# A change to a kernel

A Trainium2 kernel in raw Bass. Each change is traced through the code before it is run; then its result is given, and at the end why.

## The inputs

From the reference program:

~~~python
kernel_name = 'mk_gnn_resnorm_d1_gnn_r64_bde240'
_drawn_inputs = setup_inputs
def setup_inputs(seed: int=0):
    np.random.seed(seed)
    _w = jnp.asarray
    def _rec_inputs():
        import jax
        import jax.numpy as jnp
        _gk = jax.random.key(seed)
        x = -0.0005121 + 1.001 * jax.random.normal(jax.random.fold_in(_gk, 1), (100000, 64), jnp.float32)
        src = jax.random.randint(jax.random.fold_in(_gk, 2), (50000,), 0, 100000, jnp.int32)
        dst = jax.random.randint(jax.random.fold_in(_gk, 3), (50000,), 0, 100000, jnp.int32)
        _o = jnp.argsort(dst, stable=True)
        src = src[_o]
        dst = dst[_o]
        edge_attr_64 = -9.77346e-05 + 0.999888 * jax.random.normal(jax.random.fold_in(_gk, 12), (50000, 64), jnp.float32)
        return (x, src, dst, edge_attr_64)
    x, src, dst, edge_attr_64 = _rec_inputs()
    def _L0_gnn_setup():
        import jax, jax.numpy as jnp
        import numpy as np
        N_NODES = 50000
        N_EDGES = 12500
        D = 64
        H = 128
        key = jax.random.key(seed)
        ks = jax.random.split(key, 8)
        s = 0.05
        return {'nodes': jax.random.normal(ks[0], (N_NODES, D), jnp.float32), 'edges': jax.random.normal(ks[1], (N_EDGES, D), jnp.float32), 'We1': jax.random.normal(ks[2], (3 * D, H), jnp.float32) * s, 'be1': jnp.zeros((H,), jnp.float32), 'We2': jax.random.normal(ks[3], (H, D), jnp.float32) * s, 'be2': jnp.zeros((D,), jnp.float32), 'Wn1': jax.random.normal(ks[4], (2 * D, H), jnp.float32) * s, 'bn1': jnp.zeros((H,), jnp.float32), 'Wn2': jax.random.normal(ks[5], (H, D), jnp.float32) * s, 'bn2': jnp.zeros((D,), jnp.float32), 'senders': jax.random.randint(ks[6], (N_EDGES,), 0, N_NODES, jnp.int32), 'receivers': jax.random.randint(ks[7], (N_EDGES,), 0, N_NODES, jnp.int32)}
    _L0_gnn_all = _L0_gnn_setup()
    _L0_gnn_in = {k: v for k, v in _L0_gnn_all.items() if k in ('We1', 'be1', 'We2', 'be2', 'Wn1', 'bn1', 'Wn2', 'bn2')}
    del _L0_gnn_all
    return {'x': x, 'src': src, 'dst': dst, 'edge_attr_64': edge_attr_64, 'L0_gnn_We1': _L0_gnn_in['We1'], 'L0_gnn_be1': _L0_gnn_in['be1'], 'L0_gnn_We2': _L0_gnn_in['We2'], 'L0_gnn_be2': _L0_gnn_in['be2'], 'L0_gnn_Wn1': _L0_gnn_in['Wn1'], 'L0_gnn_bn1': _L0_gnn_in['bn1'], 'L0_gnn_Wn2': _L0_gnn_in['Wn2'], 'L0_gnn_bn2': _L0_gnn_in['bn2']}
def setup_inputs(seed=0):
    import zlib
    import numpy as np
    out = dict(_drawn_inputs(seed))
    spreads = {'L0_gnn_be1': (0.0, 0.8),
     'L0_gnn_be2': (0.0, 0.646),
     'L0_gnn_bn1': (0.0, 0.1),
     'L0_gnn_bn2': (0.0, 0.1)}
    factors = {'edge_attr_64': 3.648}
    for name, (base, spread) in spreads.items():
        noise = np.random.default_rng([zlib.crc32(name.encode()), seed]).standard_normal(out[name].shape)
        drawn = base * np.exp(spread * noise) if base else spread * noise
        out[name] = jnp.asarray(drawn.astype(out[name].dtype))
    for name, factor in factors.items():
        out[name] = (out[name] * factor).astype(out[name].dtype)
    return out
~~~

## The kernel

This version passes the check below. Parts that the changes do not touch are left out, as marked.

~~~python
from contextlib import ExitStack
import concourse.bass as bass
from concourse import mybir
P = 128
F32 = mybir.dt.float32
F32R = mybir.dt.float32r
BF16 = mybir.dt.bfloat16
AX_X = mybir.AxisListType.X
I32 = mybir.dt.int32
ALU = mybir.AluOpType
ACT = mybir.ActivationFunctionType
U = 4
GROUP = U * P
EPS = 1e-5
def gnn_resnorm(nc, x, src, dst, edges, we1, be1, we2, be2, wn1, bn1, wn2, bn2, out):
# ... lines 16 to 22 stand in the diff
    NTAIL = (N - (NG - 1) * GROUP) // U
    assert D == 64 and H == P and EG % 2 == 0 and NG % 2 == 0
    assert (EG - 1) * GROUP + ETAIL * U == E and (NG - 1) * GROUP + NTAIL * U == N
    EPAIRS, NPAIRS = EG // 2, NG // 2
# ... lines 27 to 34 left out
    BLOCK_EDGES = P
    HALF = 2 * GROUP
    BLOCKS = HALF // P
# ... lines 38 to 44 left out
    assert EROWS * ECOLS == E and N <= PLAN * PLAN * P and NPAIRS == EG and E + P <= EG * GROUP
    starts = nc.dram_tensor("starts", [PLAN, PLAN], I32, kind="Internal").ap()
# ... lines 47 to 56 stand in the diff
    PADP = (EG * GROUP - E) // U
    with ExitStack() as ctx:
        def sb(name, shape, dt=F32):
            return ctx.enter_context(nc.sbuf_tensor(name, shape, dt))
        def ps(name, shape):
            return ctx.enter_context(nc.psum_tensor(name, shape, F32))
        def sem(name):
            return ctx.enter_context(nc.semaphore(name))
        zeros = sb("zeros", [P, ZCOLS])
        ident = sb("ident", [P, P])
        earlier = sb("earlier", [P, P])
        spare = sb("spare", [P, 1])
        before = sb("before", [PLAN, PLAN])
# ... lines 70 to 91 left out
        we1_er = sb("we1_er", [P, H])
        we1_es = sb("we1_es", [P, H])
# ... lines 94 to 104 stand in the diff
        id_rows_f = sb("id_rows_f", [IDS, 2, GROUP])
# ... lines 106 to 123 left out
        ehid = sb("ehid", [P, 2, U * P])
        rec = sb("rec", [P, 2, U, REC])
        recin = sb("recin", [P, 2, U, REC])
        same = sb("same", [P, 2, P])
        same_earlier = sb("same_earlier", [P, P])
        n_earlier = sb("n_earlier", [P, 2])
# ... lines 130 to 149 stand in the diff
        meanvar = sb("meanvar", [P, 2 * U, 2])
# ... lines 151 to 154 left out
        ps_s = ps("ps_s", [P, 512])
        ps_eh = ps("ps_eh", [P, U * P])
        ps_msg = ps("ps_msg", [P, 512])
        ps_node = ps("ps_node", [P, U * P])
# ... lines 159 to 168 stand in the diff
        s_const2 = sem("s_const2")
# ... lines 170 to 186 left out
        pad_made = sem("pad_made")
        pad_out = sem("pad_out")
# ... lines 189 to 196 stand in the diff
        first_ids_in = sem("first_ids_in")
# ... lines 198 to 235 left out
        x_in = [sem(f"x_in{i}") for i in range(2)]
        res_out = [sem(f"res_out{i}") for i in range(2)]
        n_turned = sem("n_turned")
        node_copied = sem("node_copied")
        n_hidden = sem("n_hidden")
        n_relu = sem("n_relu")
        n_new = sem("n_new")
        n_added = sem("n_added")
# ... lines 244 to 247 left out
        n_rstd = sem("n_rstd")
# ... lines 249 to 255 stand in the diff
            with eng.Fori(begin + 1, end - 1) as i:
                step(i)
            step(end - 1)
        def is_first(i):
            return isinstance(i, int) and i == 0
# ... lines 261 to 267 stand in the diff
            return isinstance(i, int) and 2 * i + s == EG - 1
        def cols(t, n):
            return t.rearrange("p (u r) -> p u r", u=U)[:, :, 0:n]
        def choose(eng, fast, general_path):
            eng.wait_ge(plan_ready, 1)
# ... lines 273 to 279 left out
        def fast_pairs(eng, step, ahead=0, behind=0):
# ... lines 281 to 288 left out
        def has_half(i, s, off=0):
            return not isinstance(i, int) or 0 <= 2 * i + s - LAG + off < NPAIRS
        def half_is(i, s, h):
            return isinstance(i, int) and 2 * i + s - LAG == h
        def is_last(h):
            return isinstance(h, int) and h == NPAIRS - 1
        def rows_of_half(t, h):
            return t[bass.ds(h * HALF, HALF), :].rearrange("(w p u) d -> p w (u d)", w=2, u=U)
        def load_rows_of_half(eng, t, h, tile, slot, s_done):
            if is_last(h):
                for w, n in ((0, P), (1, NTAIL)):
                    eng.dma_start(tile[0:n, 2 * slot + w, :], rows(t, 2 * h + w, n, D)).then_inc(s_done, 16)
            else:
                eng.dma_start(tile[:, 2 * slot:2 * slot + 2, :], rows_of_half(t, h)).then_inc(s_done, 16)
        def tile_rows(t, g):
            return t[bass.ds(g * GROUP, GROUP), :].rearrange("(u p) d -> p u d", u=U)
        def last_tile_rows(t):
            first = (EG - 1) * GROUP
            return (t[first:first + TFULL * P, :].rearrange("(u p) d -> p u d", p=P),
                    t[first + TFULL * P:E, :])
        def store_rec(eng, i, s):
            g = 2 * i + s
            n = eparts(i, s)
            eng.wait_ge(dst_noted, g + 1)
            eng.wait_ge(rec_made, g + 1)
            if is_tail(i, s):
                full, rest = last_tile_rows(messages)
                eng.dma_start(full, rec[:, s, 0:TFULL, :]).then_inc(rec_out[s], 16)
                eng.dma_start(rest, rec[0:TREST, s, TFULL, :]).then_inc(rec_out[s], 16)
                return
            if by_tile(i, s):
                eng.dma_start(tile_rows(messages, g), rec[:, s, :, :]).then_inc(rec_out[s], 16)
# ... lines 321 to 324 left out
        def _(sp):
# ... lines 326 to 329 left out
                             dst.rearrange("(p e) -> p e", e=ECOLS)[1:EROWS, 0:1]).then_inc(plan_in, 16)
# ... lines 331 to 340 stand in the diff
            sp.dma_start(messages[E:EG * GROUP, :].rearrange("(p u) d -> p u d", u=U), no_message[:, :, :])\
# ... lines 342 to 358 left out
            def fast():
                def first_edges(h):
                    _, first = nc.values_load_multi_w_load_instructions(
                        starts_row[0:1, bass.ds(h * BLOCKS, BLOCKS)], engines=[mybir.EngineType.SP],
# ... lines 363 to 378 stand in the diff
                        min_val=0, max_val=N - XWIN, skip_runtime_bounds_check_because="they are kept under it")
                    if not (isinstance(i, int) and i == EARLY):
                        sp.wait_ge(xhigh_made, i - EARLY)
                        sp.wait_ge(xlow_made, i - EARLY)
                        sp.sem_inc(sp_passed, 1)
# ... lines 384 to 387 left out
                def load_places(i):
                    if not (isinstance(i, int) and i == EARLY):
                        sp.wait_ge(pick_made, i - EARLY)
                    sp.dma_start(rel_b[:, :], rels[bass.ds(i, 1), :].to_broadcast([P, GROUP])).then_inc(rel_in, 16)
# ... lines 392 to 397 left out
                def step(i):
                    for s in range(2):
                        h = 2 * i + s - LAG
                        load_next = has_half(i, s, 1) and not half_is(i, s, -1)
                        if load_next:
                            first = first_edges(h + 1)
                        if s == 0 and not (isinstance(i, int) and i > EPAIRS + 1):
                            sp.wait_ge(rec_out[1], 16 * (i - 1) + 16 * (isinstance(i, int) and i == EPAIRS + 1))
                            sp.sem_inc(sp_passed, 1)
                        elif s == 1 and not (isinstance(i, int) and i > EPAIRS):
                            sp.wait_ge(rec_out[0], 16 * i)
                            sp.sem_inc(sp_passed, 1)
# ... lines 410 to 419 left out
            def general_path():
# ... lines 421 to 430 left out
                def load_rec(i):
                    for s in range(2):
# ... lines 433 to 437 left out
                        sp.dma_start(recin[0:n, s, :, :].rearrange("p u d -> p (u d)"), rows(messages, g, n, REC))\
                          .then_inc(rec_in[s], 16)
                pairs(sp, 0, EPAIRS, load_rec)
                sp.wait_ge(scattered, 16 * U * EG)
# ... lines 442 to 451 stand in the diff
                with sp.Fori(0, NPAIRS // 2 - 2) as i:
                    for s in range(2):
                        load_nodes(i + 1, s)
                for s in range(2):
                    load_nodes(NPAIRS // 2 - 1, s)
            choose(sp, fast, general_path)
        @block.gpsimd
        def _(pool):
# ... lines 460 to 466 stand in the diff
                .then_inc(plan_iota, 1)
            pool.iota(place_i[:, :], pattern=[[1, U], [U, P // U]], base=0, channel_multiplier=0).then_inc(plan_iota, 1)
# ... lines 469 to 475 stand in the diff
                               base=0, pattern=[[-1, P]], channel_multiplier=1).then_inc(s_const2, 1)
# ... lines 477 to 479 left out
            def gather_group(i, s, receivers):
# ... lines 481 to 484 left out
                pool.sem_inc(pool_passed, 1)
# ... lines 486 to 511 left out
            def general_path():
# ... lines 513 to 518 left out
                pool.wait_ge(s_zeroed, 16 * ZPARTS)
                def scatter(i):
                    for s in range(2):
                        n = eparts(i, s)
                        for u in range(U):
# ... lines 524 to 528 left out
                            pool.sem_inc(pool_passed, 1)
# ... lines 530 to 537 left out
        def _(pe):
            def plan_count(c):
                pe.wait_ge(plan_onehots, 2 * c + 2)
                for e in range(c * ECOLS // PLAN_PARTS, (c + 1) * ECOLS // PLAN_PARTS):
                    mm = pe.matmul(ps_under, is_hi[:, e, :], under_lo[:, e, :],
                                   start=(e == 0), stop=(e == ECOLS - 1))
                mm.then_inc(plan_counted, 1)
            def plan_sum():
# ... lines 546 to 550 left out
                for c in range(3):
                    mm = pe.matmul(ps_faults, faults[:, c:c + 1], ones[:, :], start=(c == 0), stop=(c == 2))
                mm.then_inc(faults_summed, 1)
            pe.wait_ge(s_const2, 3)
            pe.wait_ge(ids_moved, 3)
            for e in range(2):
                for u in range(U):
                    t = pe.transpose(ps_ends[e][:, u * IDS:(u + 1) * IDS],
                                     id_rows_f[:, e, :].rearrange("g (p u) -> g u p", u=U)[:, u, :],
# ... lines 560 to 565 stand in the diff
                pe.wait_ge(edges_in[s], 16 * i + 16 + 16 * is_tail(i, s))
                pe.wait_ge(gathered[s], 2 * U * 16 * (i + 1))
                if not (is_first(i) and s == 0):
# ... lines 569 to 601 left out
            def hide_edges(i, s):
# ... lines 603 to 613 left out
                for v in range(2):
                    for h in range(2):
                        mm = pe.matmul(eh_half(h)[:, v * P:(v + 1) * P], we1_ss[h * D:(h + 1) * D, :],
                                       sender_t[h * D:(h + 1) * D, s, v * P:(v + 1) * P],
                                       start=False, stop=(v == 1))
                mm.then_inc(e_hidden, 1)
            def message_edges(i, s):
                g = 2 * i + s
                n = P
                pe.wait_ge(e_relu, g + 1)
# ... lines 624 to 643 stand in the diff
                    pe.wait_ge(n_added, h)
                for u in range(U):
                    mm = pe.matmul(ps_new[:, (w * U + u) * D:(w * U + u + 1) * D],
                                   nhid[:, w, u * P:(u + 1) * P], wn2_sb[:, :], start=True, stop=True)
                mm.then_inc(n_new, 1)
# ... lines 649 to 660 left out
            plan_sum()
# ... lines 662 to 682 stand in the diff
                        first = half_is(i, s, 0)
                        edges_too, nodes_too = has_edges(i), has_half(i, s)
                        if edges_too and s == 0:
                            turn_edges(i, s)
                        elif edges_too:
                            if isinstance(i, int) and i == EARLY:
                                pe.wait_ge(rr_low, 1)
                            pick_receivers(i)
                            turn_senders(i)
# ... lines 692 to 709 stand in the diff
                def edge_groups(i):
# ... lines 711 to 713 left out
                def sum_group(i):
                    for s in range(2):
                        n = eparts(i, s)
                        pe.wait_ge(rec_in[s], 16 * i + 16)
                        for u in range(U):
                            k = U * (2 * i + s) + u
# ... lines 720 to 745 stand in the diff
            choose(pe, fast, general_path)
        @block.scalar
        def _(act):
            def stage_ids(g, s, use, before=None):
                if not is_first(use):
                    act.wait_ge(gathered[s], 2 * U * 16 * use if before is None else before)
# ... lines 752 to 770 left out
            def copy_edges(i, s):
# ... lines 772 to 775 left out
                act.activation(sender_t[:, s, :], ps_s[:, 0:2 * P], ACT.Copy).then_inc(s_copied, 1)
                act.activation(edge_recv_t[:, s, :], ps_er[:, :], ACT.Copy).then_inc(er_copied, 1)
            def copy_picked(i):
# ... lines 779 to 781 left out
                act.activation(recv_t[:, :], ps_s[:, :], ACT.Copy).then_inc(s_copied, 1)
                act.activation(edge_recv_t[:, 1, :], ps_er[:, :], ACT.Copy).then_inc(er_copied, 1)
            def relu_edges(i, s, picked=False):
# ... lines 785 to 788 left out
                if picked:
                    act.activation(ehid[:, s, :], ps_eh[:, :], ACT.Relu, bias=be1_c[:, 0:1]).then_inc(e_relu, 1)
# ... lines 791 to 802 left out
            def edge_groups(i):
                for s in range(2):
                    copy_edges(i, s)
                    relu_edges(i, s)
# ... lines 807 to 817 stand in the diff
                    act.wait_ge(n_new, q - 1)
                act.activation(nhid[:, w, :], ps_nh2[w][:, :], ACT.Relu, bias=bn1_c[:, 0:1]).then_inc(n_relu, 1)
            def store_half(h, slot):
                if is_last(h):
                    for w, n in ((0, P), (1, NTAIL)):
                        act.wait_ge(n_normed, h + w + 1)
                        act.dma_start(rows(out, 2 * h + w, n, D), res[0:n, 2 * slot + w, :]).then_inc(res_out[slot], 16)
                else:
                    act.wait_ge(n_normed, h + 1)
                    act.dma_start(rows_of_half(out, h), res[:, 2 * slot:2 * slot + 2, :]).then_inc(res_out[slot], 16)
            def root_nodes(h, first):
                act.wait_ge(n_aggr, h + 1)
                if not first:
                    act.wait_ge(n_rstd, h)
                act.activation(std[:, :], meanvar[:, :, 1], ACT.Sqrt, bias=eps[:, 0:1]).then_inc(n_std, 1)
            for e, t in enumerate((src, dst)):
# ... lines 834 to 840 stand in the diff
# ... lines 841 to 844 left out
            for e, t in enumerate((dst, src)):
# ... lines 846 to 850 left out
                act.dma_start(id_rows[EPAIRS - 1:EPAIRS, e, :],
                              t[(EG - 2) * GROUP:(EG - 1) * GROUP].rearrange("(g r) -> g r", g=1))\
                   .then_inc(more_ids_in, 16)
                act.dma_start(id_rows[IDS - 1:IDS, e, 0:ETAIL * U],
# ... lines 855 to 871 stand in the diff
                        act.wait_ge(e_turned, 2 * i)
                    act.activation(xparts[:, :, :, 0:D], xwin[:, :, :, :], ACT.Copy).then_inc(xhigh_made, 1)
                act.activation(we1_rr_hi[:, :], we1_rr[:, :], ACT.Copy).then_inc(rr_high, 1)
                halve_receivers(EARLY)
                def step(i):
                    for s in range(2):
                        h = 2 * i + s - LAG
                        first = half_is(i, s, 0)
                        edges_too, nodes_too = has_edges(i), has_half(i, s)
                        if edges_too and s == 0:
                            copy_edges(i, s)
# ... lines 883 to 889 stand in the diff
                            store_rec(act, i - 1, 1)
                        if edges_too:
# ... lines 892 to 903 stand in the diff
                        if has_half(i, s, -2):
# ... lines 905 to 912 left out
            def general_path():
# ... lines 914 to 917 left out
                def sum_group(i):
                    for s in range(2):
                        n = eparts(i, s)
                        for u in range(U):
# ... lines 922 to 925 left out
                            act.activation(summed[0:n, u % 2, :], ps_sum[0:n, :], ACT.Copy).then_inc(sum_copied, 1)
                pairs(act, 0, EPAIRS, sum_group)
                def node_halves(i):
# ... lines 929 to 936 stand in the diff
                        store_half(h, s)
                pairs(act, 0, NPAIRS // 2, node_halves)
            choose(act, fast, general_path)
            act.wait_ge(res_out[0], 16 * (NPAIRS // 2))
            act.wait_ge(res_out[1], 16 * (NPAIRS // 2) + 16)
        @block.vector
        def _(dve):
# ... lines 944 to 946 left out
            dve.memset(no_message[:, :, :], 0.0).then_inc(plan_step, 1)
# ... lines 948 to 954 stand in the diff
            dve.tensor_copy(half_base[:, :], half_base_i[:, :]).then_inc(base_moved, 1)
# ... lines 956 to 969 left out
            def plan_onehot(c):
# ... lines 971 to 975 left out
                dve.tensor_tensor(under_lo[:, e, :], lo16[:, e].unsqueeze(2).to_broadcast([EROWS, n, PLAN + 1]),
                                  count_to[:, :].unsqueeze(1).to_broadcast([EROWS, n, PLAN + 1]), ALU.is_lt)\
                   .then_inc(plan_onehots, 1)
# ... lines 979 to 991 stand in the diff
# ... lines 992 to 1010 left out
            dve.tensor_scalar(tile_base[ODD:IDS, :], natural[:, :, 0], N - XWIN, None, ALU.min).then_inc(rels_made, 1)
# ... lines 1012 to 1021 left out
# ... lines 1022 to 1027 stand in the diff
            note_receivers(1, 0)
# ... lines 1029 to 1033 left out
            dve.tensor_tensor(over[:, 0, :], under[:, 1:PLAN + 1], under[:, 0:PLAN], ALU.subtract).then_inc(plan_step, 1)
            dve.wait_ge(plan_summed, 1)
            dve.tensor_copy(starts_sb[:, :], ps_starts).then_inc(starts_made, 1)
            dve.tensor_tensor(over[:, 1, :], ps_starts, limit[:, :], ALU.subtract).then_inc(plan_step, 1)
# ... lines 1038 to 1049 left out
            def add_nodes(h, slot, first):
                by_row = y[:, :, :].rearrange("p w (u d) -> p (w u) d", u=U)
                dve.wait_ge(n_new, 2 * h + 2)
# ... lines 1053 to 1059 stand in the diff
                dve.wait_ge(n_biased, h + 1)
# ... lines 1061 to 1066 left out
                dve.sem_inc(dve_passed, 1)
# ... lines 1068 to 1070 left out
            def norm_nodes(h, slot, use):
                by_row = y[:, :, :].rearrange("p w (u d) -> p (w u) d", u=U)
                result = res[:, 2 * slot:2 * slot + 2, :].rearrange("p w (u d) -> p (w u) d", u=U)
                if not is_first(use):
                    dve.wait_ge(res_out[slot], 16 * use)
# ... lines 1076 to 1089 left out
            def fast():
                def make_onehots(h, slot, use):
# ... lines 1092 to 1099 stand in the diff
                       .then_inc(base_moved, 1)
# ... lines 1101 to 1113 stand in the diff
                        dve.wait_ge(e_turned, 2 * i)
# ... lines 1115 to 1122 left out
                dve.tensor_tensor(we1_rr_lo[:, :], we1_rr[:, :], we1_rr_hi[:, :], ALU.subtract).then_inc(rr_low, 1)
# ... lines 1124 to 1126 left out
                def step(i):
                    for s in range(2):
# ... lines 1129 to 1131 left out
                        if has_half(i, s, -1):
# ... lines 1133 to 1139 stand in the diff
                            make_picks(i + 1)
                        if has_half(i, s, -1):
# ... lines 1142 to 1145 left out
            def general_path():
                dve.memset(zeros[:, :], 0.0).then_inc(zeros_made, 1)
                pairs(dve, 2, EPAIRS, edge_groups)
                def sum_group(i):
                    for s in range(2):
                        n = eparts(i, s)
                        for u in range(U):
                            k = U * (2 * i + s) + u
# ... lines 1154 to 1160 stand in the diff
                            if began2:
                                dve.wait_ge(sum_made, k - 1)
                            dve.tensor_scalar(same[0:n, b, 0:n], ps_ids[0:n, 0:n], receiver, None, ALU.is_equal)\
# ... lines 1164 to 1181 left out
                            dve.scalar_tensor_tensor(out=row_id[0:n, b:b + 1], in0=to_spare[0:n, b:b + 1],
                                                     scalar=is_later[0:n, b:b + 1], in1=receiver,
                                                     op0=ALU.mult, op1=ALU.add).then_inc(row_made, 1)
# ... lines 1185 to 1209 left out
~~~

## The check

Each version is built for the chip and then run in the instruction-level simulator with its race detector on. The run must end, and the outputs must be finite and agree with the reference within bounds. A version can fail by a data race, a semaphore race, a deadlock, NaN or inf, wrong values, a read of memory that it has not written, or a refusal by the build. The simulator fills memory that was never written with NaN and refuses most reads of bytes that still belong to an earlier tile.

## Change 1, to the kernel above

~~~diff
--- before.py
+++ after.py
@@ -16,7 +16,7 @@
     N, D = x.shape
     E = src.shape[0]
     H = we1.shape[1]
-    REC = D + 2
+    REC = H + 2
     EG = -(-E // GROUP)
     ETAIL = (E - (EG - 1) * GROUP) // U
     NG = -(-N // GROUP)
@@ -47,10 +47,10 @@
     messages = nc.dram_tensor("messages", [EG * GROUP, REC], F32, kind="Internal").ap()
     bases = nc.dram_tensor("bases", [EPAIRS, U], I32, kind="Internal").ap()
     rels = nc.dram_tensor("rels", [EPAIRS, GROUP], F32, kind="Internal").ap()
-    sums = nc.dram_tensor("sums", [N + P, D], F32, kind="Internal").ap()
-    ZPARTS = 12
-    ZCOLS = (N + P) * D // P // ZPARTS
-    assert ZCOLS * P * ZPARTS == (N + P) * D
+    sums = nc.dram_tensor("sums", [N + P, H], F32, kind="Internal").ap()
+    ZPARTS = 24
+    ZCOLS = (N + P) * H // P // ZPARTS
+    assert ZCOLS * P * ZPARTS == (N + P) * H
     sums_flat = sums.rearrange("n d -> (n d)").rearrange("(p z c) -> p z c", p=P, z=ZPARTS)
     def rows(t, g, n, width):
         return t[bass.ds(g * GROUP, n * U), :].rearrange("(p u) d -> p (u d)", u=U)
@@ -94,11 +94,15 @@
         we1_rr = sb("we1_rr", [P, H])
         we1_ss = sb("we1_ss", [P, H])
         we2_sb = sb("we2_sb", [P, D])
-        wn1_sb = sb("wn1_sb", [P, H])
+        we2_t = sb("we2_t", [D, P])
+        we2n = sb("we2n", [P, H])
+        be2_c = sb("be2_c", [D, 1])
+        be2n_b = sb("be2n_b", [P, H])
+        wn1_a = sb("wn1_a", [D, H])
+        wn1_xx = sb("wn1_xx", [P, H])
         wn2_sb = sb("wn2_sb", [P, D])
         be1_c = sb("be1_c", [P, 1])
         bn1_c = sb("bn1_c", [P, 1])
-        be2_b = sb("be2_b", [P, D])
         bn2_b = sb("bn2_b", [P, D])
         end_ids = sb("end_ids", [P, EG, 2, U], I32)
         id_rows = sb("id_rows", [IDS, 2, GROUP], I32)
@@ -130,20 +134,18 @@
         is_later = sb("is_later", [P, 2])
         to_spare = sb("to_spare", [P, 2])
         row_id = sb("row_id", [P, 2], I32)
-        summed = sb("summed", [P, 2, D])
+        summed = sb("summed", [P, 2, H])
         windows = sb("windows", [P, 2, BLOCKS, REC])
-        windows_hi = sb("windows_hi", [P, 2, BLOCKS, D], F32R)
-        windows_lo = sb("windows_lo", [P, 2, BLOCKS, D], F32R)
         place = sb("place", [P, P])
         place_i = sb("place_i", [P, P], I32)
         half_base = sb("half_base", [P, BLOCKS])
         half_base_i = sb("half_base_i", [P, BLOCKS], I32)
         in_block = sb("in_block", [P, 2, BLOCKS])
-        onehot = sb("onehot", [P, 2, BLOCKS, P], F32R)
+        onehot = sb("onehot", [P, 2, BLOCKS, P])
         no_message = sb("no_message", [PADP, U, REC])
-        xt = sb("xt", [P, 4, (U + 1) * D])
-        aggt = sb("aggt", [P, 4, U * D])
-        node_t = sb("node_t", [P, 2, U * P])
+        xt = sb("xt", [P, 4, U * D])
+        aggt = sb("aggt", [P, 4, U * H])
+        node_t = sb("node_t", [P, U * P])
         nhid = sb("nhid", [P, 2, U * P])
         y = sb("y", [P, 2, U * D])
         stats = sb("stats", [P, 2 * U, 6])
@@ -159,10 +161,11 @@
         ps_nh2 = [ps(f"ps_nh{i}", [P, U * P]) for i in range(2)]
         ps_new = ps("ps_new", [P, 512])
         ps_ids = ps_s[:, 0:P]
-        ps_sum = ps_msg[:, 0:D]
+        ps_sum = ps_msg[:, 0:H]
         ps_ends = (ps_nh2[1], ps_new)
         ps_under = ps_node[0:PLAN, 0:PLAN + 1]
         ps_starts = ps_nh2[0][0:PLAN, 0:PLAN]
+        ps_we2_t, ps_we2n, ps_be2n = ps_eh[0:D, 0:P], ps_eh[:, P:2 * P], ps_eh[:, 2 * P:3 * P]
         ps_faults = ps_nh2[1][0:1, 0:1]
         s_weights = sem("s_weights")
         s_const = sem("s_const")
@@ -189,8 +192,10 @@
         windows_in = [sem(f"windows_in{i}") for i in range(2)]
         placed = sem("placed")
         base_moved = sem("base_moved")
-        high_made = sem("high_made")
-        low_made = sem("low_made")
+        we2_turned = sem("we2_turned")
+        we2_copied = sem("we2_copied")
+        we2_joined = sem("we2_joined")
+        we2_ready = sem("we2_ready")
         onehot_made = sem("onehot_made")
         ids_padded = sem("ids_padded")
         ids_staged = sem("ids_staged")
@@ -249,7 +254,7 @@
         sp_passed = sem("sp_passed")
         n_centered = sem("n_centered")
         n_normed = sem("n_normed")
-        NWEIGHTS = 14
+        NWEIGHTS = 16
         block = ctx.enter_context(nc.Block())
         def pairs(eng, begin, end, step):
             step(begin)
@@ -261,7 +266,7 @@
         def eparts(i, s):
             return ETAIL if isinstance(i, int) and 2 * i + s == EG - 1 else P
         def eh_half(h):
-            return ps_msg[:, 2 * P:4 * P] if h else ps_eh[:, 0:2 * P]
+            return ps_s[:, 2 * P:4 * P] if h else ps_eh[:, 0:2 * P]
         def by_tile(i, s):
             return s == 1 and not (isinstance(i, int) and i < EARLY)
         def is_tail(i, s):
@@ -331,10 +336,11 @@
             for w, a in ((we1_er[:, :], we1[0:2 * D, :]), (we1_es[0:D, :], we1[0:D, :]),
                          (we1_es[D:2 * D, :], we1[2 * D:3 * D, :]), (we1_rr[0:D, :], we1[D:2 * D, :]),
                          (we1_rr[D:2 * D, :], we1[D:2 * D, :]), (we1_ss[0:D, :], we1[2 * D:3 * D, :]),
-                         (we1_ss[D:2 * D, :], we1[2 * D:3 * D, :]), (we2_sb[:, :], we2), (wn1_sb[:, :], wn1),
+                         (we1_ss[D:2 * D, :], we1[2 * D:3 * D, :]), (we2_sb[:, :], we2), (wn1_a[:, :], wn1[0:D, :]),
+                         (wn1_xx[0:D, :], wn1[D:2 * D, :]), (wn1_xx[D:2 * D, :], wn1[D:2 * D, :]),
                          (wn2_sb[:, :], wn2), (be1_c[:, :], be1.rearrange("(h o) -> h o", o=1)),
                          (bn1_c[:, :], bn1.rearrange("(h o) -> h o", o=1)),
-                         (be2_b[:, :], be2.rearrange("(a d) -> a d", a=1).to_broadcast([P, D])),
+                         (be2_c[:, :], be2.rearrange("(d o) -> d o", o=1)),
                          (bn2_b[:, :], bn2.rearrange("(a d) -> a d", a=1).to_broadcast([P, D]))):
                 sp.dma_start(w, a).then_inc(s_weights, 16)
             sp.wait_ge(pad_made, 1)
@@ -363,16 +369,17 @@
                         min_val=0, max_val=E, skip_runtime_bounds_check_because="they are counts of some of E edges")
                     return first
                 def load_windows(h, first, slot, reused):
-                    if reused:
-                        sp.wait_ge(low_made, h - 1)
-                        sp.sem_inc(sp_passed, 1)
-                    for k in range(BLOCKS):
-                        sp.dma_start(windows[:, slot, k, :], messages[bass.ds(first[k], BLOCK_EDGES), :])\
-                          .then_inc(windows_in[slot], 16)
+                    for w in range(2):
+                        if reused:
+                            sp.wait_ge(n_hidden, 2 * h - 3 + w)
+                            sp.sem_inc(sp_passed, 1)
+                        for k in range(w * U, (w + 1) * U):
+                            sp.dma_start(windows[:, slot, k, :], messages[bass.ds(first[k], BLOCK_EDGES), :])\
+                              .then_inc(windows_in[slot], 16)
                 def load_x(h, slot, reused):
                     if reused:
                         sp.wait_ge(n_added, h - 1)
-                    load_rows_of_half(sp, x, h, xt[:, :, D:(U + 1) * D], slot, x_in[slot])
+                    load_rows_of_half(sp, x, h, xt, slot, x_in[slot])
                 def load_receivers(i):
                     _, base = nc.values_load_multi_w_load_instructions(
                         bases_row[0:1, bass.ds(i * U, U)], engines=[mybir.EngineType.SP],
@@ -442,10 +449,10 @@
                 def load_nodes(i, s):
                     h = 2 * i + s
                     if not is_first(i):
-                        sp.wait_ge(n_turned, 2 * h - 2)
+                        sp.wait_ge(n_hidden, 2 * h - 2)
                         sp.sem_inc(sp_passed, 1)
                         sp.wait_ge(n_added, h - 1)
-                    load_rows_of_half(sp, x, h, xt[:, :, D:(U + 1) * D], s, x_in[s])
+                    load_rows_of_half(sp, x, h, xt, s, x_in[s])
                     load_rows_of_half(sp, sums, h, aggt, s, x_in[s])
                 for s in range(2):
                     load_nodes(0, s)
@@ -460,7 +467,6 @@
             pool.memset(ident[:, :], 0.0).then_inc(s_const, 1)
             pool.memset(earlier[:, :], 1.0).then_inc(s_const, 1)
             pool.memset(eps[:, :], EPS).then_inc(s_const, 1)
-            pool.memset(xt[:, :, 0:D], 0.0).then_inc(s_const, 1)
             pool.iota(count_i[:, :], pattern=[[1, PLAN + 1]], base=0, channel_multiplier=0).then_inc(plan_iota, 1)
             pool.iota(limit[:, :], pattern=[[GROUP, PLAN // BLOCKS], [0, BLOCKS]],
                       base=KNOWN_GROUPS * GROUP - BLOCK_EDGES, channel_multiplier=PLAN // BLOCKS * GROUP)\
@@ -469,7 +475,7 @@
             pool.iota(half_base_i[:, :], pattern=[[P, BLOCKS]], base=0, channel_multiplier=0).then_inc(plan_iota, 1)
             pool.iota(spot_i[:, :], pattern=[[1, SPAN]], base=0, channel_multiplier=SPAN).then_inc(plan_iota, 1)
             pool.iota(row_id[:, 0:1], pattern=[[0, 1]], base=N, channel_multiplier=1).then_inc(plan_iota, 1)
-            pool.wait_ge(s_const, 4)
+            pool.wait_ge(s_const, 3)
             pool.affine_select(out=ident[:, :], in_=ident[:, :], compare_op=ALU.not_equal, fill=1.0,
                                base=0, pattern=[[-1, P]], channel_multiplier=1).then_inc(s_const2, 1)
             pool.affine_select(out=earlier[:, :], in_=earlier[:, :], compare_op=ALU.is_gt, fill=0.0,
@@ -560,6 +566,11 @@
                                      ident[0:IDS, 0:IDS])
             t.then_inc(ids_turned, 1)
             pe.wait_ge(s_weights, 16 * NWEIGHTS)
+            pe.transpose(ps_we2_t, we2_sb[:, :], ident[:, :]).then_inc(we2_turned, 1)
+            pe.wait_ge(we2_copied, 1)
+            pe.matmul(ps_we2n, we2_t[:, :], wn1_a[:, :], start=True, stop=True)
+            pe.matmul(ps_be2n, be2_c[:, :].to_broadcast([D, P]), wn1_a[:, :], start=True, stop=True).then_inc(we2_joined, 1)
+            pe.wait_ge(we2_ready, 1)
             def turn_edges(i, s):
                 g = 2 * i + s
                 n = P
@@ -624,20 +635,23 @@
                 if not (is_first(i) and s == 0):
                     pe.wait_ge(rec_made, g)
                 for u in range(U):
-                    mm = pe.matmul(ps_msg[0:n, u * D:(u + 1) * D], ehid[:, s, u * P:u * P + n], we2_sb[:, :],
+                    mm = pe.matmul(ps_msg[0:n, u * H:(u + 1) * H], ehid[:, s, u * P:u * P + n], we2n[:, :],
                                    start=True, stop=True)
                 mm.then_inc(e_msg, 1)
-            def turn_x(q, w, slot, first):
+            def turn_x(h, slot, first):
                 if not first:
-                    pe.wait_ge(node_copied, q)
+                    pe.wait_ge(node_copied, h)
                 for u in range(U):
-                    pe.transpose(ps_node[:, u * P:(u + 1) * P], xt[:, 2 * slot + w, u * D:(u + 2) * D], ident[:, :])
-            def hide_nodes(q, w, first):
-                pe.wait_ge(node_copied, q + 1)
+                    t = pe.transpose(ps_node[:, u * P:(u + 1) * P],
+                                     xt[:, 2 * slot:2 * slot + 2, u * D:(u + 1) * D], ident[:, :])
+                t.then_inc(n_turned, 1)
+            def hide_x(h, first):
+                pe.wait_ge(node_copied, h + 1)
                 if not first:
-                    pe.wait_ge(n_relu, q - 1)
-                pe.matmul(ps_nh2[w][:, :], wn1_sb[:, :], node_t[:, w, :], start=True, stop=True)\
-                  .then_inc(n_hidden, 1)
+                    pe.wait_ge(n_relu, 2 * h)
+                for w in range(2):
+                    pe.matmul(ps_nh2[w][:, :], wn1_xx[w * D:(w + 1) * D, :], node_t[w * D:(w + 1) * D, :],
+                              start=True, stop=False)
             def new_nodes(h, w, first):
                 pe.wait_ge(n_relu, 2 * h + w + 1)
                 if w == 0 and not first:
@@ -662,21 +676,17 @@
             hide_edges(1, 1)
             message_edges(1, 1)
             def fast():
-                def turn_nodes(i, s, w):
+                def add_messages(i, s, w):
                     h = 2 * i + s - LAG
-                    q = 2 * h + w
                     if w == 0:
-                        pe.wait_ge(low_made, h + 1)
-                        pe.wait_ge(x_in[1 - s], 16 * (i - 2 + s + half_is(i, s, NPAIRS - 1)))
+                        pe.wait_ge(windows_in[1 - s], 16 * BLOCKS * (i - 2 + s))
                         pe.wait_ge(onehot_made, h + 1)
-                    turn_x(q, w, 1 - s, half_is(i, s, 0) and w == 0)
                     for b in range(U):
-                        for part in (windows_hi, windows_lo):
-                            mm = pe.matmul(ps_node[0:D, :].rearrange("p (u b r) -> p b u r", u=U, b=U)[:, b, :, :],
-                                           part[:, 1 - s, U * w + b, :],
-                                           onehot[:, 1 - s, U * w + b, :].rearrange("p (u r) -> p u r", u=U),
-                                           start=(part is windows_hi), stop=(part is windows_lo))
-                    mm.then_inc(n_turned, 1)
+                        mm = pe.matmul(ps_nh2[w][:, :].rearrange("p (u b r) -> p b u r", u=U, b=U)[:, b, :, :],
+                                       windows[:, 1 - s, U * w + b, 0:H],
+                                       onehot[:, 1 - s, U * w + b, :].rearrange("p (u r) -> p u r", u=U),
+                                       start=False, stop=(b == U - 1))
+                    mm.then_inc(n_hidden, 1)
                 def step(i):
                     for s in range(2):
                         h = 2 * i + s - LAG
@@ -692,18 +702,19 @@
                         if has_half(i, s, -1):
                             new_nodes(h - 1, 1, False)
                         if nodes_too:
-                            turn_nodes(i, s, 0)
+                            pe.wait_ge(x_in[1 - s], 16 * (i - 2 + s + half_is(i, s, NPAIRS - 1)))
+                            turn_x(h, 1 - s, first)
                         if edges_too and s == 0:
                             hide_edges(i, s)
                         elif edges_too:
                             hide_picked(i)
                         if nodes_too:
-                            turn_nodes(i, s, 1)
-                            hide_nodes(2 * h, 0, first)
+                            hide_x(h, first)
+                            add_messages(i, s, 0)
                         if edges_too:
                             message_edges(i, s)
                         if nodes_too:
-                            hide_nodes(2 * h + 1, 1, first)
+                            add_messages(i, s, 1)
                             new_nodes(h, 0, first)
                 fast_pairs(pe, step)
             def general_path():
@@ -720,26 +731,25 @@
                             began = not (is_first(i) and s == 0 and u == 0)
                             if began:
                                 pe.wait_ge(same_made, k)
-                            pe.matmul(ps_ids[:, 0:n], recin[0:n, s, u, D:D + 1].to_broadcast([n, P]),
+                            pe.matmul(ps_ids[:, 0:n], recin[0:n, s, u, H:H + 1].to_broadcast([n, P]),
                                       ident[0:n, 0:n], start=True, stop=True).then_inc(ids_spread, 1)
                             pe.wait_ge(same_made, k + 1)
                             if began:
                                 pe.wait_ge(sum_copied, k)
-                            pe.matmul(ps_sum[0:n, :], same[0:n, u % 2, 0:n], recin[0:n, s, u, 0:D],
+                            pe.matmul(ps_sum[0:n, :], same[0:n, u % 2, 0:n], recin[0:n, s, u, 0:H],
                                       start=True, stop=True).then_inc(sum_made, 1)
                 pairs(pe, 0, EPAIRS, sum_group)
                 def node_halves(i):
                     for s in range(2):
                         h = 2 * i + s
                         pe.wait_ge(x_in[s], 32 * i + (64 if isinstance(i, int) and h == NPAIRS - 1 else 32))
+                        turn_x(h, s, is_first(i) and s == 0)
+                        hide_x(h, is_first(i) and s == 0)
                         for w in range(2):
-                            turn_x(2 * h + w, w, s, is_first(i) and s == 0 and w == 0)
                             for u in range(U):
-                                t = pe.transpose(ps_node[0:D, u * P:(u + 1) * P],
-                                                 aggt[:, 2 * s + w, u * D:(u + 1) * D], ident[:, :])
-                            t.then_inc(n_turned, 1)
-                        for w in range(2):
-                            hide_nodes(2 * h + w, w, is_first(i) and s == 0)
+                                mm = pe.matmul(ps_nh2[w][:, u * P:(u + 1) * P], aggt[:, 2 * s + w, u * H:(u + 1) * H],
+                                               ident[:, :], start=False, stop=(u == U - 1))
+                            mm.then_inc(n_hidden, 1)
                         for w in range(2):
                             new_nodes(h, w, is_first(i) and s == 0)
                 pairs(pe, 0, NPAIRS // 2, node_halves)
@@ -807,11 +817,11 @@
                     if has_edges(i + 1):
                         load_rows(i + 1, s)
                     stage_ahead(i, s)
-            def copy_nodes(q, w, first):
-                act.wait_ge(n_turned, q + 1)
+            def copy_nodes(h, first):
+                act.wait_ge(n_turned, h + 1)
                 if not first:
-                    act.wait_ge(n_hidden, q - 1)
-                act.activation(node_t[:, w, :], ps_node[:, :], ACT.Copy).then_inc(node_copied, 1)
+                    act.wait_ge(n_hidden, 2 * h)
+                act.activation(node_t[:, :], ps_node[:, :], ACT.Copy).then_inc(node_copied, 1)
             def relu_nodes(q, w, first):
                 act.wait_ge(n_hidden, q + 1)
                 if not first:
@@ -834,7 +844,7 @@
                 act.dma_start(end_ids[:, 0:FIRST_GROUPS, e, :],
                               t[0:FIRST_GROUPS * GROUP].rearrange("(g p u) -> p g u", p=P, u=U))\
                    .then_inc(first_ids_in, 16)
-            act.wait_ge(s_const, 4)
+            act.wait_ge(s_const, 3)
             act.activation(warm[:, :], eps[:, :], ACT.Sqrt, bias=eps[:, 0:1]).then_inc(warmed, 1)
             act.wait_ge(first_ids_in, 32)
             for g in range(2):
@@ -855,17 +865,15 @@
                               t[(EG - 1) * GROUP:E].rearrange("(g r) -> g r", g=1)).then_inc(more_ids_in, 16)
             stage_ids(2, 0, 1)
             act.wait_ge(warmed, 1)
-            act.wait_ge(s_weights, 16 * NWEIGHTS)
+            act.wait_ge(we2_turned, 1)
+            act.activation(we2_t[:, :], ps_we2_t, ACT.Copy).then_inc(we2_copied, 1)
+            act.wait_ge(we2_joined, 1)
+            act.activation(be2n_b[:, :], ps_be2n, ACT.Copy)
+            act.activation(we2n[:, :], ps_we2n, ACT.Copy).then_inc(we2_ready, 1)
             edge_groups(0)
             act.wait_ge(ids_laid, 4)
             edge_groups(1)
             def fast():
-                def halve_windows(h, slot, use):
-                    act.wait_ge(windows_in[slot], 16 * BLOCKS * (use + 1))
-                    if not is_first(use):
-                        act.wait_ge(n_turned, 2 * h - 2)
-                    act.activation(windows_hi[:, slot, :, :], windows[:, slot, :, 0:D], ACT.Copy)\
-                       .then_inc(high_made, 1)
                 def halve_receivers(i):
                     act.wait_ge(xwin_in, 16 * U * (i - EARLY + 1))
                     if not (isinstance(i, int) and i == EARLY):
@@ -883,7 +891,7 @@
                         elif edges_too:
                             copy_picked(i)
                         if nodes_too:
-                            copy_nodes(2 * h, 0, first)
+                            copy_nodes(h, first)
                         if s == 1 and edges_too:
                             store_rec(act, i, 0)
                         if s == 0 and has_edges(i - 1):
@@ -892,12 +900,8 @@
                             relu_edges(i, s, picked=(s == 1))
                         if has_edges(i + 1):
                             load_rows(i + 1, s)
-                        if nodes_too:
-                            copy_nodes(2 * h + 1, 1, first)
                         if has_half(i, s, -1):
                             root_nodes(h - 1, half_is(i, s, 1))
-                        if has_half(i, s, 1):
-                            halve_windows(h + 1, s, i - 2)
                         if nodes_too:
                             relu_nodes(2 * h, 0, first)
                             relu_nodes(2 * h + 1, 1, first)
@@ -929,8 +933,7 @@
                     for s in range(2):
                         h = 2 * i + s
                         first = is_first(i) and s == 0
-                        for w in range(2):
-                            copy_nodes(2 * h + w, w, first)
+                        copy_nodes(h, first)
                         for w in range(2):
                             relu_nodes(2 * h + w, w, first)
                         root_nodes(h, first)
@@ -948,7 +951,7 @@
             dve.memset(faults[:, :], 0.0).then_inc(plan_step, 1)
             dve.memset(ones[:, :], 1.0).then_inc(plan_step, 1)
             dve.wait_ge(plan_step, 3)
-            dve.memset(no_message[:, :, D:REC], -1.0).then_inc(pad_made, 1)
+            dve.memset(no_message[:, :, H:REC], -1.0).then_inc(pad_made, 1)
             dve.wait_ge(plan_iota, 6)
             dve.tensor_copy(count_to[:, :], count_i[:, :]).then_inc(plan_step, 1)
             dve.tensor_copy(place[:, :], place_i[:, :]).then_inc(placed, 1)
@@ -979,13 +982,13 @@
             def note_receivers(i, s):
                 if not is_first(i):
                     dve.wait_ge(rec_out[s], 16 * i)
-                dve.tensor_copy(rec[:, s, :, D:D + 2],
+                dve.tensor_copy(rec[:, s, :, H:REC],
                                 end_ids[:, bass.ds(2 * i + s, 1), 1, :].rearrange("p g u -> p (g u)")
                                 .unsqueeze(2).to_broadcast([P, U, 2])).then_inc(dst_noted, 1)
             def make_rec(i, s):
                 dve.wait_ge(e_msg, 2 * i + s + 1)
-                dve.tensor_tensor(rec[:, s, :, 0:D], ps_msg[:, 0:U * D].rearrange("p (u d) -> p u d", u=U),
-                                  be2_b[:, :].unsqueeze(1).to_broadcast([P, U, D]), ALU.add)\
+                dve.tensor_tensor(rec[:, s, :, 0:H], ps_msg[:, :].rearrange("p (u d) -> p u d", u=U),
+                                  be2n_b[:, :].unsqueeze(1).to_broadcast([P, U, H]), ALU.add)\
                    .then_inc(rec_made, 1)
             def edge_groups(i):
                 for s in range(2):
@@ -1022,6 +1025,7 @@
             plan_onehot(1)
             plan_onehot(2)
             dve.wait_ge(s_weights, 16 * NWEIGHTS)
+            dve.wait_ge(we2_ready, 1)
             make_rec(0, 0)
             plan_onehot(3)
             make_rec(0, 1)
@@ -1053,7 +1057,7 @@
                 if not first:
                     dve.wait_ge(n_centered, h)
                 dve.tensor_tensor(y[:, :, :], ps_new[:, :].rearrange("p (w c) -> p w c", w=2),
-                                  xt[:, 2 * slot:2 * slot + 2, D:(U + 1) * D], ALU.add).then_inc(n_added, 1)
+                                  xt[:, 2 * slot:2 * slot + 2, :], ALU.add).then_inc(n_added, 1)
                 dve.wait_ge(n_added, h + 1)
                 dve.tensor_tensor(by_row, by_row, bn2_b[:, :].unsqueeze(1).to_broadcast([P, 2 * U, D]), ALU.add)\
                    .then_inc(n_biased, 1)
@@ -1092,8 +1096,8 @@
                     dve.wait_ge(windows_in[slot], 16 * BLOCKS * (use + 1))
                     dve.wait_ge(base_moved, h + 1)
                     if not is_first(use):
-                        dve.wait_ge(n_turned, 2 * h - 2)
-                    dve.tensor_tensor(in_block[:, slot, :], windows[:, slot, :, D], half_base[:, :], ALU.subtract)\
+                        dve.wait_ge(n_hidden, 2 * h - 2)
+                    dve.tensor_tensor(in_block[:, slot, :], windows[:, slot, :, H], half_base[:, :], ALU.subtract)\
                        .then_inc(placed, 1)
                     dve.wait_ge(placed, h + 3)
                     dve.tensor_scalar(half_base[:, :], half_base[:, :], float(HALF), None, ALU.add)\
@@ -1101,13 +1105,6 @@
                     dve.tensor_tensor(onehot[:, slot, :, :], place[:, :].unsqueeze(1).to_broadcast([P, BLOCKS, P]),
                                       in_block[:, slot, :].unsqueeze(2).to_broadcast([P, BLOCKS, P]), ALU.is_equal)\
                        .then_inc(onehot_made, 1)
-                def make_low(h, slot, use):
-                    dve.wait_ge(high_made, h + 1)
-                    dve.wait_ge(windows_in[slot], 16 * BLOCKS * (use + 1))
-                    if not is_first(use):
-                        dve.wait_ge(n_turned, 2 * h - 2)
-                    dve.tensor_tensor(windows_lo[:, slot, :, :], windows[:, slot, :, 0:D], windows_hi[:, slot, :, :],
-                                      ALU.subtract).then_inc(low_made, 1)
                 def make_picks(i):
                     dve.wait_ge(rel_in, 16 * (i - EARLY + 1))
                     if not (isinstance(i, int) and i == EARLY):
@@ -1133,7 +1130,6 @@
                             add_nodes(h - 1, s, half_is(i, s, 1))
                         if has_half(i, s, 1):
                             make_onehots(h + 1, s, i - 2)
-                            make_low(h + 1, s, i - 2)
                         if s == 0 and has_edges(i):
                             make_receivers_low(i)
                         if s == 1 and has_edges(i + 1):
@@ -1154,7 +1150,7 @@
                             b = u % 2
                             began2 = not (is_first(i) and s == 0 and u < 2)
                             began = not (is_first(i) and s == 0 and u == 0)
-                            receiver = recin[0:n, s, u, D:D + 1]
+                            receiver = recin[0:n, s, u, H:H + 1]
                             if u == 0:
                                 dve.wait_ge(rec_in[s], 16 * i + 16)
                             dve.wait_ge(ids_spread, k + 1)
~~~

### Trace

1. Hunks in order.
- REC 66→130; `sums` is [N+P, H]; ZPARTS 24.
- Weights: `we2_t`, `we2n`, `be2_c`, `be2n_b`, `wn1_a`, `wn1_xx` replace `wn1_sb`, `be2_b`.
- `windows_hi/lo` go; `onehot` becomes F32; `xt` loses its zero block; `aggt` widens; `node_t` becomes one slot; `ps_sum` widens; three views of `ps_eh` are added.
- Semaphores `we2_turned/copied/joined/ready` replace `high_made/low_made`; NWEIGHTS is 16; `eh_half(1)` moves from `ps_msg` to `ps_s`.
- SP: weight list, `load_windows` split by w, `load_x`, `load_nodes`. Pool: one memset removed, `s_const` 3.
- PE: weight product, 512-column messages, `turn_x`, `hide_x`, `add_messages`, step order, general path.
- ACT: weight copies, `copy_nodes`, halving removed. DVE: ids at H, `make_rec`, `add_nodes`, `make_onehots`, `make_low` removed.

2. Sizes. x is (100000, 64) and E is 50000, so EG = 98, NG = 196, EPAIRS = 49, NPAIRS = 98. (N+P)*H/128 = 100128 and 24*4172 = 100128, so the assert holds with ZCOLS still 4172. SBUF per partition: -8192 (hi/lo), +4096 (windows), +4096 (rec, recin), about +1796 (weights), +512, +1024, -1024 (xt), +4096 (aggt), -2048: about +4.3 KB. The full total cannot be formed because declarations are left out. The printed PSUM tensors keep their shapes.

3. NWEIGHTS. The loop gives er, es twice, rr twice, ss twice, we2 (8), wn1_a, xx twice (11), wn2, be1, bn1, be2_c, bn2 (16). That matches 16.

4. Algebra. Old rows 0:D of the node input were sums and D:2D were x, so `wn1[0:D]` belongs to messages. `we2_t` [64,128] against `wn1_a` [64,128] gives We2·Wn1a, [128,128]. `be2_c` broadcast gives be2·Wn1a on each partition, added once per edge in `make_rec`. Summing after the linear map equals mapping the sum. The stride-0 stationary form already occurs with `recin`.

5. Weight chain. PE waits s_weights, transposes into `ps_eh[0:D,0:P]`, increments `we2_turned`; ACT copies; PE waits `we2_copied`, writes columns 128:384; ACT waits `we2_joined`; PE waits `we2_ready` before edges. The two engines never hold the `ps_eh` bank together. Each start clears bits only, and nothing accumulates there. ACT lost its own s_weights wait, but `we2_turned` follows the PE wait on all 16 loads, so `be1_c` is covered. ACT's `stage_ids(2, 0, 1)` ahead of it waits on gathers, for which no printed line needs the PE product.

6. Is `be2n_b` complete when DVE passes `we2_ready`? Its activation has no increment; the next one has. ScalarE is a strict FIFO according to the Trainium skill's PSUM page. That page does not separately state that a later activation's completion covers an earlier one's write, so a small doubt stays here. DVE does wait `we2_ready` before `make_rec(0, 0)`, and PE reads `we2n` after the same wait.

7. `s_const`: three increments remain and both printed waiters ask 3. No printed line still waits for 4. Names removed (`wn1_sb`, `be2_b`, `low_made`) have no printed leftover.

8. Does `eh_half(1)` in `ps_s` collide? In fast, PE s=0 runs turn_edges, turn_x, hide_edges, hide_x, add_messages, then message_edges, which waits `e_relu` g+1; only then does s=1 rewrite `ps_s` through pick_receivers. So ReLU reads end first. The copy of `ps_s[:, 0:2P]` precedes the `er_copied` copy on ACT, and the hidden layer needs both. Most of the start-up order (649-660) and the head of hide_edges are left out; the printed end has hide_edges(1,1), message_edges(1,1).

9. Messages now fill all of `ps_msg`; `pe.wait_ge(rec_made, g)` guards DVE's read of the prior group. `make_rec` reads 512 columns as [P,4,128] with one PSUM input. Ids occupy H:H+2, matching note_receivers, make_onehots, recin and the -1 fill in `no_message`.

10. x path. `turn_x` input [P,2,64] gives rows w*64+d, columns u*128+p. `wn1_xx` has the same weights in both halves, so K = 64 at start partitions 0 and 64 matches on both operands. The new operand is a two-level free pattern for the transpose input; its element steps stay in the partition, and 2*64 = 128 matches the output. The skill states no bar to it.

11. Accumulation. `hide_x` uses start=True over 512 columns of each `ps_nh2[w]`, setting every bit. `add_messages` uses start=False; block b writes columns u*128+b*32+r. `place` holds u+4r, and node 128b+4r+u sits at p=32b+r: the same column as x. Stop falls on b=3. The two banks have separate groups, and ACT's ReLU of bank 0 runs beside PE writes to bank 1 only.

12. Counts. x_in's formula gives LAG 5: half 0 at i=2, s=1, slot 0, windows wait 128*1 = eight DMAs. Half 1 at i=3, s=0, slot 1, wait 128. Middle, half 20: i=12, s=1, slot 0, 128*11, correct for use 10. Last, half 97: i=51, s=0, slot 1, 128*49; x_in 16*50 covers the extra tail DMA.

13. Window reuse. Loading half h waits n_hidden 2h-3 for blocks 0-3; add_messages(h-2, 0) brings it to 2(h-2)+1 = 2h-3. Blocks 4-7 wait 2h-2, from w=1. DVE's id read is covered because PE had waited `onehot_made` h-1. Half 2 uses 1 and 2; half 20 uses 37 and 38; half 97 uses 191 and 192. `onehot` overwrite waits 2h-2, also right.

14. node path. `copy_nodes(h)` waits n_hidden 2h, after hide_x(h-1) and its adds; `turn_x(h)` waits node_copied h; `hide_x(h)` waits n_relu 2h. At h=1 these are 2, 1, 2. relu_nodes waits n_hidden 2h+1 and 2h+2. xt reuse waits n_added h-1, which follows n_new and thus turn_x. Loads fill each xt row; tail partitions 40 up hold earlier loads.

15. Could the later release of windows deadlock? SP for h+1 waits n_hidden 2h, made by PE one step before. That PE step needs onehot_made h, x h-1 and rec_made of an earlier group, all issued in earlier steps. ACT's ReLU waits only for e_hidden and earlier work. No cycle forms in the printed order; parts of SP and DVE steps are left out.

16. `hide_x(0)` now precedes the onehot wait, while `ps_nh2` held plan values. PE's `choose` waits `plan_ready`, downstream of the fault sum, and message_edges has waited rec_made 4 by then.

17. General path: `aggt` [P,128] against ident gives the transposed sums, accumulating on hide_x; stop at u=3. load_nodes waits n_hidden 2h-2, covering both operands.

18. Weighing. No certain fault appears. The riskiest new access is the split overwrite of `windows`, closed by `sp.wait_ge(n_hidden, 2 * h - 3 + w)`. Residual doubts are the uncounted `be2n_b` copy, the hidden start-up order around `ps_s`, the two-level transpose operand and the SBUF total. The forecast is a pass.

Verdict before the run: it passes the check (chance of passing: 80 in 100).

### Result

The version was refused by the build.

~~~text
AssertionError: matmul: the stationary operand (lhsT) lowers to [[1024, 128], [256, 2], [1, 64]], which must be a [K, M] pattern with exactly one free dimension (got 3 dims including the partition dim); slice or rearrange lhsT so its free dims merge (the compiler back end: "RHS AP can only have one free dimension")
  line 719, in fast: fast_pairs(pe, step)
  line 287, in fast_pairs: step(i)
  line 706, in step: turn_x(h, 1 - s, first)
  line 645, in turn_x: t = pe.transpose(ps_node[:, u * P:(u + 1) * P],
~~~

## Trying a fix

The message concerns the stationary operand of `turn_x`. After the change an `xt` partition holds 4 * 256 = 1024 elements, hence [1024, 128]. The new slice `xt[:, 2 * slot:2 * slot + 2, u * D:(u + 1) * D]` takes two rows 256 apart, [256, 2], and 64 elements of each, [1, 64]. As 64 is not 256, these two dims cannot merge, and a stationary operand may have only one free dim. Step 10 checked the count 2*64 = 128 and missed this rule. The repair here gives each transpose one row, yet leaves w=1 on partitions 64 to 127, where `hide_x` reads it. Two transposes per u do that without touching the loads. Pairing adjacent u instead would send two row tiles into one `ps_nh2` bank. Other printed stationary operands have one free dim.

~~~diff
--- before.py
+++ after.py
@@ -643,6 +643,7 @@
                     pe.wait_ge(node_copied, h)
                 for u in range(U):
-                    t = pe.transpose(ps_node[:, u * P:(u + 1) * P],
-                                     xt[:, 2 * slot:2 * slot + 2, u * D:(u + 1) * D], ident[:, :])
+                    for w in range(2):
+                        t = pe.transpose(ps_node[w * D:(w + 1) * D, u * P:(u + 1) * P],
+                                         xt[:, 2 * slot + w, u * D:(u + 1) * D], ident[:, :])
                 t.then_inc(n_turned, 1)
             def hide_x(h, first):
~~~

Each stationary operand is now one run of 64 elements, and the pair fills the same 128 partitions of `ps_node`. The last transpose still carries the single `n_turned` increment, so no count moves. The output at partition 64 is a column tile the array offers; in `turn_x` nothing accumulates in `ps_node`. The build stopped before any race or value was tested, so the uncounted `be2n_b` copy and the hidden order around `ps_s` remain the main risks. A pass is likelier than not. Chance of passing: 77 in 100.

The patched version was refused by the build.

~~~text
DOES NOT COMPILE: (Matmult: I-2406)Source Kernel "kernel:"File "kernel.py",line 646 [INTERNAL_ERROR] [NCC_IBIR151] PSUM partition on transpose matrix multiplication outputs must be 0, got partition 64 instead!
[cut]
~~~

### A second try, on top of the first

The first fault is gone: no one-free-dim refusal appears. The patch fell short, because it brought a second refusal that its cause had overlooked. The message, cut after the back end's frames, says that a transpose's PSUM output must start at partition 0 and got 64. In `turn_x` the patched output is `ps_node[w * D:(w + 1) * D, ...]`; with D = 64, w=1 starts at 64, already at half 0. The rule names transpose matmuls. The Trainium skill's TensorE page allows an ordinary matmul's output as a column tile at 64. With a slice of `xt` as stationary operand and `ident` as moving operand, an ordinary matmul gives the same [64, 128] transpose, as the change's `aggt` product already does. The two row groups that `hide_x` reads and the `n_turned` count then stay as they are.

~~~diff
--- before.py
+++ after.py
@@ -644,6 +644,7 @@
                 for u in range(U):
                     for w in range(2):
-                        t = pe.transpose(ps_node[w * D:(w + 1) * D, u * P:(u + 1) * P],
-                                         xt[:, 2 * slot + w, u * D:(u + 1) * D], ident[:, :])
+                        t = pe.matmul(ps_node[w * D:(w + 1) * D, u * P:(u + 1) * P],
+                                      xt[:, 2 * slot + w, u * D:(u + 1) * D], ident[:, :],
+                                      start=True, stop=True)
                 t.then_inc(n_turned, 1)
             def hide_x(h, first):
~~~

An ordinary matmul with K = 128 and 64 output partitions at 64 is a legal column tile, so the transpose rule no longer applies. Each output block starts and stops on its own, so no sum depends on earlier bits. Multiplying by `ident` returns the values as long as `xt` is finite, which full earlier loads ensure in the tail. Nothing past the build has run yet: the `be2n_b` copy and the hidden `ps_s` order keep real weight. Chance of passing: 77 in 100.

The patched version passed the check.

The run confirms that the patch cures the fault for the check: the build, race detector and values passed, though nothing ran on a chip. No wait or count moved. The patch gives up the one 128-row transpose per u: eight products with `ident` replace four transposes per half. Splitting the operand alone does not suffice: the first try's "Two transposes per u do that" was wrong, because the build refuses a float32 transpose whose output starts at partition 64. No other printed place needs mending.

## Why change 1 failed

One build rule refused change 1, and a second refused its first patch. Both come from the messages: a stationary operand has one free dim, and a transpose, in float32 as here, writes PSUM from partition 0. In a PE transpose the data is that operand, by the formula on the Trainium skill's TensorE page. Before change 1, `xt[:, 2 * slot + w, u * D:(u + 2) * D]` was one contiguous run of 128 elements, and its output took all partitions of `ps_node`, so both rules were kept.

On a chip. The build refuses this version, so no program exists and nothing reaches a chip.

The trace in hindsight. Step 10 went wrong. It reached the right line and named the "two-level free pattern for the transpose input", then closed with "The skill states no bar to it". That conclusion did not follow: the count of columns does not tell whether they form one dimension.

The printed declaration and slice gave the shape. The removed transpose read one contiguous slice, which the removed zero block had served. The new stationary pattern was therefore new in kind, and its steps should have been written out.

Step 18 listed the operand only as a residual doubt and put the `windows` overwrite first. Its other doubts, the `be2n_b` copy, the order around `ps_s` and the SBUF total, caused no failure when the patched version ran. The growth in step 2, about 4.3 KB, and the half counts in step 12 recount correctly.

To carry over. When a change gives a transpose or matmul a stationary operand sliced over more than one free dim, write out the [step, count] list: without `perf_mode=DoubleRow` the free dims must merge into one, so each outer step must equal the inner step times the inner count. In a PE transpose the data is the stationary operand, and in float32, as here, the output must start at PSUM partition 0; an ordinary float32 matmul with the identity may start at partition 64.
